# A change to a kernel

A Trainium2 kernel in Tile for eight cores. Each change is traced through the code before it is run; then its result is given, and at the end why.

## The inputs

From the reference program:

~~~python
kernel_name = 'mk_seq_preln_d1_jaxref_r4_00af31'
~~~

The reference program's inputs, by name, type and shape, before any split over the cores:

~~~text
L0_attn_x: bfloat16 [4, 2048, 256]
L0_attn_Wq: bfloat16 [256, 256]
L0_attn_bq: bfloat16 [256]
L0_attn_Wk: bfloat16 [256, 256]
L0_attn_bk: bfloat16 [256]
L0_attn_Wv: bfloat16 [256, 256]
L0_attn_bv: bfloat16 [256]
L0_attn_Wo: bfloat16 [256, 256]
L0_attn_bo: bfloat16 [256]
L0_ffn_W_r: bfloat16 [256, 256]
L0_ffn_W_k: bfloat16 [256, 256]
L0_ffn_W_v: bfloat16 [256, 256]
L0_ffn_mu_r: bfloat16 [256]
L0_ffn_mu_k: bfloat16 [256]
~~~

## The kernel

This version passes the check below. Lines that stand in the diff are not repeated here, as marked.

~~~python
# ... lines 1 to 3 stand in the diff
from concourse.masks import make_identity
F32 = mybir.dt.float32
BF16 = mybir.dt.bfloat16
ACT = mybir.ActivationFunctionType
ALU = mybir.AluOpType
# ... lines 9 to 18 stand in the diff
def input_shard_spec():
    return {"L0_attn_x": (("core_a", "core_b"), None, None)}
def kernel(tc, ins, outs):
    nc = tc.nc
    x = ins["L0_attn_x"]
# ... lines 24 to 93 stand in the diff
        xb = cst.tile([128, NT, E], F32, name="xb")
        wkT = cst.tile([128, 2, E], BF16, name="wkT")
        wvT = cst.tile([128, 2, E], BF16, name="wvT")
        woT = cst.tile([128, 2, E], BF16, name="woT")
        wrA = cst.tile([128, 2, E], BF16, name="wrA")
        wrB = cst.tile([128, 2, E], BF16, name="wrB")
        wkA = cst.tile([128, 2, E], BF16, name="wkA")
        wkB = cst.tile([128, 2, E], BF16, name="wkB")
        wv2 = cst.tile([128, 2, E], BF16, name="wv2")
        def wt_psum(w, bank):
            for ih in range(2):
                for oh in range(2):
                    nc.tensor.transpose(bank[:, ih * 256 + oh * 128: ih * 256 + oh * 128 + 128],
                                        wnat[w][:, oh, ih * 128:(ih + 1) * 128], ident[:])
            return bank[:, 0:512].rearrange("p (i o) -> p i o", i=2)
# ... lines 109 to 121 stand in the diff
        kT = cst.tile([128, 2, N], BF16, name="kT")
        qT = cst.tile([128, 2, 2, NT * NQ], BF16, name="qT")
        xnT = cst.tile([128, 2, N], BF16, name="xnT")
        xn_all = cst.tile([128, NB, E], BF16, name="xn_all")
# ... lines 126 to 147 stand in the diff
                    nc.tensor.matmul(bank[:, u * 256:(u + 1) * 256],
                                     lhsT=xnT[:, i, (kb + u) * 128:(kb + u + 1) * 128],
                                     rhs=wvT[:, i, :], start=(i == 0), stop=(i == 1))
            nc.vector.tensor_tensor(
                out=v_aug[:, kb:kb + 2, :, 0:16],
# ... lines 153 to 182 stand in the diff
        acc = {}
        stile = {}
        def emit_s(n):
            ch = chunks[n]
            s = stile[n] = ps_s.tile([128, 3, 512], F32, name="s", tag="s")
            for i in range(4):
                for u, (t, kq, h) in enumerate(ch):
                    G, j, e = h // 8, (h % 8) // 2, h % 2
                    kb = 4 * kq + i
                    nc.tensor.matmul(s[:, u, i * NQ:(i + 1) * NQ],
                                     lhsT=kT[32 * j:32 * j + 32, G, kb * 128:(kb + 1) * 128],
                                     rhs=qT[32 * j:32 * j + 32, e, G, t * NQ:(t + 1) * NQ],
                                     start=True, stop=True)
# ... lines 196 to 204 stand in the diff
                first = kq == 0 and h == HORDER[0]
                last = kq == 3 and h == HORDER[-1]
                if first:
                    acc[t] = ps_a.tile([128, 512], F32, name="acc", tag="acc")
                for i in range(4):
                    o = (u * 4 + i) * NQ
# ... lines 211 to 257 stand in the diff
                    for q, (wA, sh) in enumerate(((wkB, 0), (wkA, 1))):
                        for i in range(2):
                            nc.tensor.matmul(bk[:, o * NQ:(o + 1) * NQ], lhsT=wA[:, i, o * 128:(o + 1) * 128],
                                             rhs=yT[:, i, c0 - 1 + sh:c0 - 1 + sh + NQ],
                                             start=(q == 0 and i == 0), stop=(q == 1 and i == 1))
# ... lines 263 to 302 stand in the diff
            late.setdefault(n, []).append(f)
        def w_late(k):
            a = wt_psum(("L0_attn_Wo", "L0_ffn_W_r", "L0_ffn_W_k", "L0_ffn_W_v")[k], mbank(BF16))
# ... lines 306 to 328 stand in the diff
            a = wt_psum("L0_attn_Wq", wt[:, 1, :])
            for e in range(2):
                nc.scalar.mul(wq[:, :, e, :, :].rearrange("p i G (j e d) -> p i (G j) e d", e=2, d=16)[:, :, :, e, :],
# ... lines 332 to 421 stand in the diff
                    f()
            for n in sorted(late):
                for f in late[n]:
                    f()
~~~

## The check

Each version is built for the chip and then run in the instruction-level simulator with its race detector on. The run must end, and the outputs must be finite and agree with the reference within bounds. A version can fail by a data race, a semaphore race, a deadlock, NaN or inf, wrong values, a read of memory that it has not written, or a refusal by the build. The simulator fills memory that was never written with NaN and refuses most reads of bytes that still belong to an earlier tile. Tile gives a tile its slot at its first write; tiles of one tag take their slots in the order in which the code first writes them, while other ready work may be reordered; a deadlock over slots is found when the kernel is built.

## Change 1, to the kernel above

~~~diff
--- before.py
+++ after.py
@@ -1,3 +1,4 @@
+import contextlib
 import numpy as np
 import concourse.bass as bass
 from concourse import mybir
@@ -9,10 +10,9 @@
 AX = mybir.AxisListType
 E = 256
 H = 16
-D = 16
 N = 2048
-NQ = 114
-NT = 9
+NQ = 128
+NT = 8
 NB = 16
 HORDER = (0, 2, 4, 6, 1, 3, 5, 7, 8, 10, 12, 14, 9, 11, 13, 15)
 STAND_IN = 52.0
@@ -24,70 +24,75 @@
     out = outs[0]
     pid = nc.sync.partition_id()
     half = nc.sync.snap(pid % 2)
-    start = nc.sync.snap((pid % 2) * 1024)
-    other = nc.sync.snap(2047 - (pid % 2) * 1024)
-    import contextlib
+    own = nc.sync.snap((pid % 2) * 1024)
+    oth = nc.sync.snap(1024 - (pid % 2) * 1024)
+    halo = nc.sync.snap(2047 - (pid % 2) * 1024)
     with contextlib.ExitStack() as st:
         cst = st.enter_context(tc.tile_pool(name="cst", bufs=1))
         wk = st.enter_context(tc.tile_pool(name="wk", bufs=2))
         ps_s = st.enter_context(tc.psum_pool(name="ps_s", bufs=2))
         ps_a = st.enter_context(tc.psum_pool(name="ps_a", bufs=1))
         ps_m = st.enter_context(tc.psum_pool(name="ps_m", bufs=1))
+        nc.scalar.preload_act_table(ACT.Exp)
         x_sb = cst.tile([128, NB, E], BF16, name="x_sb")
-        xv = x[0, :, :].rearrange("(b p) f -> p b f", p=128)
-        xq = cst.tile([128, NT, E], BF16, name="xq")
         wnat = {}
         for w in ("L0_attn_Wk", "L0_attn_Wq", "L0_attn_Wv", "L0_attn_Wo", "L0_ffn_W_r", "L0_ffn_W_k", "L0_ffn_W_v"):
             wnat[w] = cst.tile([128, 2, E], BF16, name="n_" + w)
         def load_w(eng, w):
             eng.dma_start(out=wnat[w][:], in_=ins[w][:, :].rearrange("(o p) f -> p o f", p=128))
-        nc.sync.dma_start(out=x_sb[:, 0:2, :], in_=xv[:, 0:2, :])
-        nc.sync.dma_start(out=x_sb[:, 2:4, :], in_=xv[:, 2:4, :])
+        def load_x(b0, nb):
+            r0 = own + b0 * 128 if b0 < 8 else oth + (b0 - 8) * 128
+            nc.sync.dma_start(out=x_sb[:, b0:b0 + nb, :],
+                              in_=x[0, bass.ds(r0, nb * 128), :].rearrange("(b p) f -> p b f", p=128))
+        ident = cst.tile([128, 128], BF16, name="ident")
+        make_identity(nc, ident[:])
+        zt = cst.tile([128, 512], BF16, name="zt")
+        nc.vector.memset(zt[:], 0.0)
         load_w(nc.scalar, "L0_attn_Wk")
         load_w(nc.scalar, "L0_attn_Wq")
-        nc.sync.dma_start(out=xq[0:1, 0, :], in_=x[0, bass.ds(other, 1), :])
-        nc.sync.dma_start(out=xq[1:NQ, 0, :], in_=x[0, bass.ds(start, NQ - 1), :])
+        load_x(0, 2)
+        load_x(2, 2)
+        cols = cst.tile([128, 3, 2], BF16, name="cols")
+        def load_col(k, vn):
+            nc.gpsimd.dma_start(out=cols[:, k, :], in_=ins[vn][:].rearrange("(c p) -> p c", p=128),
+                                allow_slow_non_contiguous=True)
+        load_col(0, "L0_attn_bq")
+        chan = np.arange(128)
+        par = (chan // 16) % 2
+        hm = np.zeros((128, 2, 16), np.float32)
+        for g in range(2):
+            hm[chan, g, 8 * g + chan // 16] = 1.0
+        ptab = nc.inline_tensor(np.concatenate([np.stack([1 - par, par], 1), hm.reshape(128, 32)], 1).astype(np.float32),
+                                name="ptab")
+        pm = cst.tile([128, 34], F32, name="pm")
+        nc.gpsimd.dma_start(out=pm[:], in_=ptab[:, :])
+        hmask = pm[:, 2:34].rearrange("p (g h) -> p g h", g=2)
         load_w(nc.scalar, "L0_attn_Wv")
-        cols = cst.tile([128, 4, 2], BF16, name="cols")
-        for k, vn in enumerate(("L0_attn_bk", "L0_attn_bq", "L0_ffn_mu_r", "L0_ffn_mu_k")):
-            eng = nc.scalar if k < 1 else nc.gpsimd
-            eng.dma_start(out=cols[:, k, :], in_=ins[vn][:].rearrange("(c p) -> p c", p=128),
-                          allow_slow_non_contiguous=True)
-        par = (np.arange(128) // 16) % 2
-        ptab = nc.inline_tensor(np.stack([1 - par, par], 1).astype(np.float32), name="ptab")
-        pm = cst.tile([128, 2], F32, name="pm")
-        nc.gpsimd.dma_start(out=pm[:], in_=ptab[:, :])
-        nc.sync.dma_start(out=x_sb[:, 4:8, :], in_=xv[:, 4:8, :])
+        load_x(4, 4)
         bv_bc = cst.tile([128, E], BF16, name="bv_bc")
         bo_bc = cst.tile([128, E], BF16, name="bo_bc")
         nc.sync.dma_start(out=bv_bc[:], in_=ins["L0_attn_bv"][:].partition_broadcast(128))
-        nc.sync.dma_start(out=x_sb[:, 8:12, :], in_=xv[:, 8:12, :])
-        nc.sync.dma_start(out=x_sb[:, 12:16, :], in_=xv[:, 12:16, :])
-        nc.vector.memset(xq[:, NT - 1, :], 0.0)
-        nc.sync.dma_start(
-            out=xq[0:NQ, 1:8, :],
-            in_=x[0, bass.ds(start + 113, 7 * NQ), :].rearrange("(t p) f -> p t f", p=NQ))
-        nc.sync.dma_start(out=xq[0:113, 8, :], in_=x[0, bass.ds(start + 911, 113), :])
+        load_x(8, 4)
+        load_x(12, 4)
+        hx = cst.tile([1, E], BF16, name="hx")
+        nc.sync.dma_start(out=hx[:], in_=x[0, bass.ds(halo, 1), :])
         for w in ("L0_attn_Wo", "L0_ffn_W_r", "L0_ffn_W_k", "L0_ffn_W_v"):
             load_w(nc.sync, w)
         nc.sync.dma_start(out=bo_bc[:], in_=ins["L0_attn_bo"][:].partition_broadcast(128))
-        table = nc.inline_tensor(np.stack([np.zeros(128), np.ones(128)]).astype(np.float32), name="half_table")
-        halff = cst.tile([128, 1], F32, name="halff")
-        nc.sync.dma_start(out=halff[:], in_=table[bass.ds(half, 1), :].rearrange("o p -> p o"),
-                          allow_slow_non_contiguous=True)
-        nc.scalar.preload_act_table(ACT.Exp)
-        ident = cst.tile([128, 128], BF16, name="ident")
-        make_identity(nc, ident[:])
-        mhalf = cst.tile([128, 5], F32, name="mhalf")
+        table = nc.inline_tensor(np.array([[0.0], [1.0]], np.float32), name="half_table")
+        halff = cst.tile([1, 1], F32, name="halff")
+        nc.sync.dma_start(out=halff[:], in_=table[bass.ds(half, 1), :])
+        mhalf = cst.tile([128, 4], F32, name="mhalf")
         nc.gpsimd.memset(mhalf[:], -0.5)
         wq = cst.tile([128, 2, 2, 2, 128], BF16, name="wq")
-        nc.gpsimd.memset(wq[:], 0.0)
+        nc.vector.memset(wq[:], 0.0)
+        ones = cst.tile([128, 128], BF16, name="ones")
         v_aug = cst.tile([128, NB, H, 17], BF16, name="v_aug")
         rec_all = cst.tile([128, NT, H], F32, name="rec_all")
+        rec_h = cst.tile([128, 2], F32, name="rec_h")
         yT = cst.tile([128, 2, NT * NQ + 1], BF16, name="yT")
         NP = 4
-        pbuf = [cst.tile([128, 3 * 4 * NQ + 16], BF16, name=f"pbuf{i}") for i in range(NP)]
-        obs = [cst.tile([128, E], BF16, name=f"ob{t}") for t in range(NT)]
+        pbuf = [cst.tile([128, 3 * 512], BF16, name=f"pbuf{i}") for i in range(NP)]
         bias_q = cst.tile([128, 2, 2], F32, name="bias_q")
         mu = cst.tile([128, 2, 2], F32, name="mu")
         mu1 = cst.tile([128, 2, 2], F32, name="mu1")
@@ -109,13 +114,17 @@
         def mbank(dt):
             n = 512 if dt == F32 else 1024
             return ps_m.tile([128, n], dt, name="m", tag="m")
-        def ln_stats(src, npart, mv):
-            bs = wk.tile([128, 6], F32, name="bs", tag="bs", bufs=4)
+        def warm(dst, k):
+            for _ in range(k):
+                nc.tensor.matmul(dst, lhsT=zt[:, 0:128], rhs=zt[:, 0:dst.shape[-1]], start=True, stop=True)
+        def bn(src, npart=128, cnt=[0]):
+            cnt[0] += 1
+            bs = wk.tile([128, 6], F32, name="bs", tag="bs", bufs=8)
             nc.vector.bn_stats(out=bs[:npart], in_=src)
-            nc.vector.bn_aggr(out=mv, in_=bs[:npart])
-        def ln_rstd(mv, n, npart, rs):
-            ve = wk.tile([128, 5], F32, name="ve", tag="ve", bufs=4)
-            nc.vector.tensor_scalar(out=ve[:npart, :n], in0=mv, scalar1=1e-5, scalar2=None, op0=ALU.add)
+            return bs
+        def rstd(var, n, npart, rs):
+            ve = wk.tile([128, 4], F32, name="ve", tag="ve", bufs=4)
+            nc.vector.tensor_scalar(out=ve[:npart, :n], in0=var, scalar1=1e-5, scalar2=None, op0=ALU.add)
             nc.gpsimd.tensor_tensor(out=rs, in0=ve[:npart, :n], in1=mhalf[:npart, :n], op=ALU.pow)
         def ln_apply(dst, src, mean, rs):
             nc.vector.tensor_scalar(out=dst, in0=src, scalar1=mean, scalar2=rs, op0=ALU.subtract, op1=ALU.mult)
@@ -126,22 +135,43 @@
         mv_all = cst.tile([128, NB, 2], F32, name="mv_all")
         rs_all = cst.tile([128, NB], F32, name="rs_all")
         nmr = cst.tile([128, NB], F32, name="nmr")
-        def quad_tr(qd, bank):
-            for b in range(4):
+        bst = {}
+        def stats(b):
+            bst[b] = bn(x_sb[:, b, :])
+        def aggr(b):
+            nc.vector.bn_aggr(out=mv_all[:, b, :], in_=bst[b][:])
+        def blk_rstd(b0, n):
+            rstd(mv_all[:, b0:b0 + n, 1], n, 128, rs_all[:, b0:b0 + n])
+        def v_apply(b):
+            ln_apply(xn_all[:, b, :], x_sb[:, b, :], mv_all[:, b, 0:1], rs_all[:, b:b + 1])
+        def blk_nmr(b0, n):
+            sl = slice(b0, b0 + n)
+            nc.vector.scalar_tensor_tensor(out=nmr[:, sl], in0=mv_all[:, sl, 0], scalar=-1.0, in1=rs_all[:, sl],
+                                           op0=ALU.mult, op1=ALU.mult)
+        def p_apply(b):
+            nc.gpsimd.tensor_scalar(out=xn_all[:, b, :], in0=x_sb[:, b, :], scalar1=rs_all[:, b:b + 1],
+                                    scalar2=nmr[:, b:b + 1], op0=ALU.mult, op1=ALU.add)
+        def blk_tr(b0, n, bank, eng="dve"):
+            for b in range(n):
                 for i in range(2):
-                    nc.tensor.transpose(bank[:, i * 512 + b * 128: i * 512 + b * 128 + 128],
-                                        xn_all[:, 4 * qd + b, i * 128:(i + 1) * 128], ident[:])
-            nc.vector.tensor_copy(xnT[:, :, qd * 512:(qd + 1) * 512],
-                                  bank[:, :].rearrange("p (i c) -> p i c", i=2))
-        def quad_k(qd, G, bank, eng):
+                    nc.tensor.transpose(bank[:, i * n * 128 + b * 128: i * n * 128 + b * 128 + 128],
+                                        xn_all[:, b0 + b, i * 128:(i + 1) * 128], ident[:])
+            dst = xnT[:, :, b0 * 128:(b0 + n) * 128]
+            src = bank[:, 0:2 * n * 128].rearrange("p (i c) -> p i c", i=2)
+            if eng == "act":
+                nc.scalar.copy(dst, src)
+            else:
+                nc.vector.tensor_copy(dst, src)
+        def quad_k(qd, G, bank, split=False):
             for i in range(2):
                 nc.tensor.matmul(bank[:, 0:512], lhsT=wkT[:, i, G * 128:(G + 1) * 128],
                                  rhs=xnT[:, i, qd * 512:(qd + 1) * 512], start=(i == 0), stop=(i == 1))
             dst = kT[:, G, qd * 512:(qd + 1) * 512]
-            if eng == "act":
-                nc.scalar.activation(out=dst, in_=bank[:, 0:512], func=ACT.Identity, bias=cols[:, 0, G:G + 1])
+            if split:
+                nc.scalar.copy(dst[:, 0:256], bank[:, 0:256])
+                nc.vector.tensor_copy(dst[:, 256:512], bank[:, 256:512])
             else:
-                nc.vector.tensor_scalar(out=dst, in0=bank[:, 0:512], scalar1=cols[:, 0, G:G + 1], scalar2=None, op0=ALU.add)
+                nc.vector.tensor_copy(dst, bank[:, 0:512])
         def pair_v(kb, bank):
             for u in range(2):
                 for i in range(2):
@@ -153,30 +183,16 @@
                 in0=bank[:, 0:512].rearrange("p (u h d) -> p u h d", u=2, h=H),
                 in1=bv_bc[:, :].rearrange("p (h d) -> p h d", h=H).unsqueeze(1).to_broadcast([128, 2, H, 16]),
                 op=ALU.add)
-        mvq = cst.tile([128, NT, 2], F32, name="mvq")
-        rsq = cst.tile([128, NT], F32, name="rsq")
-        qtmp = {}
-        def q_apply(t):
-            xn = qtmp["xn"] = wk.tile([128, E], BF16, name="xnq", tag="xnq")
-            ln_apply(xn[:NQ, :], xq[:NQ, t, :], mvq[:NQ, t, 0:1], rsq[:NQ, t:t + 1])
-        def q_tr(t, bt):
-            xn = qtmp["xn"]
+        def q_mm(t, e, G, dst):
             for i in range(2):
-                nc.tensor.transpose(bt[:, i * 128:i * 128 + NQ], xn[:NQ, i * 128:(i + 1) * 128], ident[:NQ, :NQ])
-            qtmp["xqT"] = wk.tile([128, 2, NQ], BF16, name="xqT", tag="xqT")
-            nc.vector.tensor_copy(qtmp["xqT"][:], bt[:, 0:256].rearrange("p (i c) -> p i c", i=2)[:, :, 0:NQ])
-        def q_proj(t, bq):
-            xqT = qtmp["xqT"]
-            for e in range(2):
-                for G in range(2):
-                    o = (e * 2 + G) * NQ
-                    for i in range(2):
-                        nc.tensor.matmul(bq[:, o:o + NQ], lhsT=wq[:, i, e, G, :],
-                                         rhs=xqT[:, i, :], start=(i == 0), stop=(i == 1))
+                nc.tensor.matmul(dst, lhsT=wq[:, i, e, G, :], rhs=xnT[:, i, t * NQ:(t + 1) * NQ],
+                                 start=(i == 0), stop=(i == 1))
+        def q_proj(t, e, bq):
+            for G in range(2):
+                q_mm(t, e, G, bq[:, G * NQ:(G + 1) * NQ])
             nc.vector.tensor_tensor(
-                out=qT[:, :, :, t * NQ:(t + 1) * NQ],
-                in0=bq[:, 0:4 * NQ].rearrange("p (e g c) -> p e g c", e=2, g=2),
-                in1=bias_q[:, :, :].unsqueeze(3).to_broadcast([128, 2, 2, NQ]), op=ALU.add)
+                out=qT[:, e, :, t * NQ:(t + 1) * NQ], in0=bq[:, 0:2 * NQ].rearrange("p (g c) -> p g c", g=2),
+                in1=bias_q[:, e, :].unsqueeze(2).to_broadcast([128, 2, NQ]), op=ALU.add)
         units = [(t, kq, h) for t in range(NT) for kq in range(4) for h in HORDER]
         chunks = [units[i:i + 3] for i in range(0, len(units), 3)]
         NC = len(chunks)
@@ -196,9 +212,9 @@
         def emit_exp(n):
             p_ = pbuf[n % NP]
             nu = len(chunks[n])
-            nc.scalar.activation(out=p_[:, 0:nu * 4 * NQ].rearrange("p (u c) -> p u c", u=nu),
-                                 in_=stile[n][:, 0:nu, 0:4 * NQ], func=ACT.Exp, bias=-STAND_IN)
-        def emit_pv(n):
+            nc.scalar.activation(out=p_[:, 0:nu * 512], in_=stile[n][:, 0:nu, :].rearrange("p u c -> p (u c)"),
+                                 func=ACT.Exp, bias=-STAND_IN)
+        def emit_pv(n, extra):
             p_ = pbuf[n % NP]
             done = []
             for u, (t, kq, h) in enumerate(chunks[n]):
@@ -211,47 +227,52 @@
                     nc.tensor.matmul(acc[t][:, h * 17:(h + 1) * 17], lhsT=p_[:, o:o + 128],
                                      rhs=v_aug[:, 4 * kq + i, h, :], start=first and i == 0, stop=last and i == 3,
                                      skip_group_check=True)
+                if kq == 3 and h == HORDER[7]:
+                    normalise(t, 0)
                 if last:
+                    normalise(t, 1)
                     done.append(t)
-                    normalise(t)
+            if not done:
+                for _ in range(extra):
+                    nc.tensor.matmul(acc[t][:, 272:512], lhsT=zt[:, 0:128], rhs=zt[:, 0:240], start=False, stop=False,
+                                     skip_group_check=True)
             return done
         hs_ = {}
-        def normalise(t):
-            a3 = acc[t][:, 0:H * 17].rearrange("p (h c) -> p h c", h=H)
-            nc.vector.reciprocal(rec_all[:NQ, t, :], a3[:NQ, :, 16])
-            hs = hs_[t] = wk.tile([128, E], BF16, name="hs", tag="hs")
-            nc.vector.tensor_tensor(out=hs[:NQ, :].rearrange("p (h d) -> p h d", h=H), in0=a3[:NQ, :, 0:16],
-                                    in1=rec_all[:NQ, t, :].unsqueeze(2).to_broadcast([NQ, H, 16]), op=ALU.mult)
+        def normalise(t, G):
+            a3 = acc[t][:, 136 * G:136 * G + 136].rearrange("p (h c) -> p h c", h=8)
+            rec = rec_all[:, t, 8 * G:8 * G + 8]
+            nc.vector.reciprocal(rec, a3[:, :, 16])
+            hs = hs_[t, G] = wk.tile([128, 128], BF16, name=f"hs{G}", tag=f"hs{G}")
+            nc.vector.tensor_tensor(out=hs[:].rearrange("p (h d) -> p h d", h=8), in0=a3[:, :, 0:16],
+                                    in1=rec.unsqueeze(2).to_broadcast([128, 8, 16]), op=ALU.mult)
         def post(t):
             T = {}
             c0 = t * NQ + 1
-            def s1():
-                bt = mbank(BF16)
-                hs = hs_[t]
+            def s1(bt=None):
+                bt = bt or mbank(BF16)
+                hT = T["hT"] = wk.tile([128, 2, NQ], BF16, name="hT", tag="hT")
                 for i in range(2):
-                    nc.tensor.transpose(bt[:, i * 128:i * 128 + NQ], hs[:NQ, i * 128:(i + 1) * 128], ident[:NQ, :NQ])
-                hT = T["hT"] = wk.tile([128, 2, NQ], BF16, name="hT", tag="hT")
-                nc.vector.tensor_copy(hT[:], bt[:, 0:256].rearrange("p (i c) -> p i c", i=2)[:, :, 0:NQ])
+                    nc.tensor.transpose(bt[:, i * 128:i * 128 + NQ], hs_[t, i][:], ident[:])
+                nc.vector.tensor_copy(hT[:], bt[:, 0:256].rearrange("p (i c) -> p i c", i=2))
             def s2():
                 bo, hT = mbank(F32), T["hT"]
                 for i in range(2):
-                    nc.tensor.matmul(bo[:NQ, 0:256], lhsT=hT[:, i, :], rhs=woT[:, i, :], start=(i == 0), stop=(i == 1))
-                x1 = T["x1"] = wk.tile([128, E], F32, name="x1", tag="x1")
-                nc.vector.tensor_tensor(out=x1[:NQ, :], in0=bo[:NQ, 0:256], in1=xb[:NQ, t, :], op=ALU.add)
+                    nc.tensor.matmul(bo[:, 0:256], lhsT=hT[:, i, :], rhs=woT[:, i, :], start=(i == 0), stop=(i == 1))
+                x1 = T["x1"] = wk.tile([128, E], F32, name="x1", tag="x1", bufs=3)
+                nc.vector.tensor_tensor(out=x1[:], in0=bo[:, 0:256], in1=xb[:, t, :], op=ALU.add)
+                bs = bn(x1[:])
                 mv = T["mv"] = wk.tile([128, 2], F32, name="mv2", tag="mv2")
                 rs = T["rs"] = wk.tile([128, 1], F32, name="rs2", tag="rs2")
-                ln_stats(x1[:NQ, :], NQ, mv[:NQ, :])
-                ln_rstd(mv[:NQ, 1:2], 1, NQ, rs[:NQ, :])
+                nc.vector.bn_aggr(out=mv[:], in_=bs[:])
+                rstd(mv[:, 1:2], 1, 128, rs[:])
             def s3():
                 y = T["y"] = wk.tile([128, E], BF16, name="y", tag="y")
-                ln_apply(y[:NQ, :], T["x1"][:NQ, :], T["mv"][:NQ, 0:1], T["rs"][:NQ, 0:1])
+                ln_apply(y[:], T["x1"][:], T["mv"][:, 0:1], T["rs"][:, 0:1])
             def s4():
                 bt, y = mbank(BF16), T["y"]
                 for i in range(2):
-                    nc.tensor.transpose(bt[:, i * 128:i * 128 + NQ], y[:NQ, i * 128:(i + 1) * 128], ident[:NQ, :NQ])
-                nc.vector.tensor_copy(yT[:, :, c0:c0 + NQ], bt[:, 0:256].rearrange("p (i c) -> p i c", i=2)[:, :, 0:NQ])
-                if t == 0:
-                    nc.vector.tensor_scalar(out=yT[:, :, 1:2], in0=yT[:, :, 1:2], scalar1=halff[:], scalar2=None, op0=ALU.mult)
+                    nc.tensor.transpose(bt[:, i * 128:i * 128 + NQ], y[:, i * 128:(i + 1) * 128], ident[:])
+                nc.vector.tensor_copy(yT[:, :, c0:c0 + NQ], bt[:, 0:256].rearrange("p (i c) -> p i c", i=2))
             def s5():
                 bk = mbank(F32)
                 for o in range(2):
@@ -263,40 +284,98 @@
                 u_ = wk.tile([128, 2 * NQ], F32, name="u_", tag="u_")
                 nc.vector.tensor_scalar(out=u_[:], in0=bk[:, 0:2 * NQ], scalar1=0.0, scalar2=None, op0=ALU.max)
                 ka = T["ka"] = wk.tile([128, 2, NQ], BF16, name="ka", tag="ka")
-                nc.vector.scalar_tensor_tensor(out=ka[:].rearrange("p o c -> p (o c)"), in0=u_[:], scalar=0.5, in1=u_[:],
-                                               op0=ALU.mult, op1=ALU.mult)
+                nc.vector.tensor_tensor(out=ka[:].rearrange("p o c -> p (o c)"), in0=u_[:], in1=u_[:], op=ALU.mult)
             def s6():
                 br = T["br"] = mbank(F32)
                 for q, (wA, sh) in enumerate(((wrB, 0), (wrA, 1))):
                     for i in range(2):
-                        nc.tensor.matmul(br[:NQ, 0:256], lhsT=yT[:, i, c0 - 1 + sh:c0 - 1 + sh + NQ], rhs=wA[:, i, :],
+                        nc.tensor.matmul(br[:, 0:256], lhsT=yT[:, i, c0 - 1 + sh:c0 - 1 + sh + NQ], rhs=wA[:, i, :],
                                          start=(q == 0 and i == 0), stop=(q == 1 and i == 1))
             def s7():
                 th = T["th"] = wk.tile([128, E], F32, name="th", tag="th")
-                nc.scalar.activation(out=th[:NQ, :], in_=T["br"][:NQ, 0:256], func=ACT.Tanh, scale=0.5)
+                nc.scalar.activation(out=th[:], in_=T["br"][:, 0:256], func=ACT.Tanh, scale=0.5)
             def s8():
                 bv, ka = mbank(F32), T["ka"]
                 for o in range(2):
-                    nc.tensor.matmul(bv[:NQ, 0:256], lhsT=ka[:, o, :], rhs=wv2[:, o, :], start=(o == 0), stop=(o == 1))
+                    nc.tensor.matmul(bv[:, 0:256], lhsT=ka[:, o, :], rhs=wv2[:, o, :], start=(o == 0), stop=(o == 1))
                 mm = wk.tile([128, E], F32, name="mm", tag="mm")
-                nc.vector.scalar_tensor_tensor(out=mm[:NQ, :], in0=T["th"][:NQ, :], scalar=1.0, in1=bv[:NQ, 0:256],
+                nc.vector.scalar_tensor_tensor(out=mm[:], in0=T["th"][:], scalar=1.0, in1=bv[:, 0:256],
                                                op0=ALU.add, op1=ALU.mult)
-                ob = obs[t]
-                nc.vector.tensor_tensor(out=ob[:NQ, :], in0=mm[:NQ, :], in1=T["x1"][:NQ, :], op=ALU.add)
+                ob = T["ob"] = cst.tile([128, E], BF16, name=f"ob{t}")
+                nc.vector.tensor_tensor(out=ob[:], in0=mm[:], in1=T["x1"][:], op=ALU.add)
             def s9():
-                ob = obs[t]
+                ob = T["ob"]
                 ev = cst.tile([128, 8, E], BF16, name=f"ev{t}")
                 with tc.collective(replica_groups=[list(range(8))], shared_outs=[ev[:]], sems=1) as cc:
                     (recv,) = cc.sems
                     inc = cc.remote_dma_broadcast_einops(ev[:], ob[:], remote_sem=recv, repeat="R p f -> S p R f")
                     cc.wait_inc(recv, inc, acquire=[ev[:]])
                 ov = out[:, :, :].rearrange("b n f -> (b n) f").rearrange("(r n) f -> n r f", r=8)
-                if t == 0:
-                    nc.sync.dma_start(out=ov[0:NQ - 1], in_=ev[1:NQ])
-                else:
-                    nr = NQ if t < NT - 1 else NQ - 1
-                    nc.sync.dma_start(out=ov[t * NQ - 1:t * NQ - 1 + nr], in_=ev[0:nr])
-            return [(1, s1), (2, s2), (4, s3), (5, s4), (6, s5), (7, s6), (8, s7), (10, s8), (11, s9)]
+                nc.sync.dma_start(out=ov[t * NQ:(t + 1) * NQ], in_=ev[:])
+            d = 10 if t == 0 else 0
+            return [(1, s1), (2, s2), (4, s3), (5, s4), (6 + d, s5), (8 + d, s6), (9 + d, s7), (10 + d, s8), (11 + d, s9)]
+        X = {}
+        def h_q():
+            b = mbank(F32)
+            for G in range(2):
+                for e in range(2):
+                    for i in range(2):
+                        nc.tensor.matmul(b[:, G:G + 1], lhsT=wq[:, i, e, G, :], rhs=xnT[:, i, N - 1:N],
+                                         start=(e == 0 and i == 0), stop=(e == 1 and i == 1))
+            qh = wk.tile([128, 2], F32, name="qh", tag="qh", bufs=1)
+            nc.vector.scalar_tensor_tensor(out=qh[:], in0=cols[:, 0, :], scalar=4.0, in1=b[:, 0:2], op0=ALU.mult, op1=ALU.add)
+            X["qd"] = wk.tile([128, 2, 8], BF16, name="qd", tag="qd", bufs=1)
+            for G in range(2):
+                nc.vector.tensor_scalar(out=X["qd"][:, G, :], in0=hmask[:, G, 8 * G:8 * G + 8], scalar1=qh[:, G:G + 1],
+                                        scalar2=None, op0=ALU.mult)
+        def h_s():
+            b = X["s"] = mbank(F32)
+            for kb in range(NB):
+                for G in range(2):
+                    nc.tensor.matmul(b[:, kb * 16 + G * 8:kb * 16 + G * 8 + 8], lhsT=kT[:, G, kb * 128:(kb + 1) * 128],
+                                     rhs=X["qd"][:, G, :], start=True, stop=True)
+        def h_exp():
+            X["p"] = wk.tile([128, NB, H], BF16, name="ph", tag="ph", bufs=1)
+            nc.scalar.activation(out=X["p"][:].rearrange("p k h -> p (k h)"), in_=X["s"][:, 0:256], func=ACT.Exp,
+                                 bias=-STAND_IN)
+        def h_pv():
+            b = X["o"] = mbank(F32)
+            for c in range(3):
+                for kb in range(NB):
+                    lhs = ones[:] if c == 2 else v_aug[:, kb, 8 * c:8 * c + 8, 0:16]
+                    nc.tensor.matmul(b[:, c * 16:(c + 1) * 16], lhsT=lhs, rhs=X["p"][:, kb, :],
+                                     start=(kb == 0), stop=(kb == NB - 1))
+            nd = wk.tile([128, 2, 2, 16], F32, name="nd", tag="nd", bufs=1)
+            nc.vector.tensor_tensor(out=nd[:, 0], in0=b[:, 0:32].rearrange("p (g h) -> p g h", g=2), in1=hmask, op=ALU.mult)
+            nc.vector.tensor_tensor(out=nd[:, 1], in0=b[:, 32:48].unsqueeze(1).to_broadcast([128, 2, 16]), in1=hmask,
+                                    op=ALU.mult)
+            nr = wk.tile([128, 2, 2], F32, name="nr", tag="nr", bufs=1)
+            nc.vector.tensor_reduce(out=nr[:], in_=nd[:], axis=AX.X, op=ALU.add)
+            nc.vector.reciprocal(rec_h[:], nr[:, 1, :])
+            X["h"] = wk.tile([128, 2], BF16, name="hh", tag="hh", bufs=1)
+            nc.vector.tensor_tensor(out=X["h"][:], in0=nr[:, 0, :], in1=rec_h[:], op=ALU.mult)
+        def h_o():
+            b = mbank(F32)
+            for i in range(2):
+                nc.tensor.matmul(b[0:1, 0:256], lhsT=X["h"][:, i:i + 1], rhs=woT[:, i, :], start=(i == 0), stop=(i == 1))
+            x1 = X["x1"] = wk.tile([1, E], F32, name="x1h", tag="x1h", bufs=1)
+            nc.vector.tensor_tensor(out=x1[:], in0=b[0:1, 0:256], in1=bo_bc[0:1, :], op=ALU.add)
+            nc.vector.tensor_tensor(out=x1[:], in0=x1[:], in1=hx[:], op=ALU.add)
+            bs = bn(x1[:], 1)
+            mv = X["mv"] = wk.tile([1, 2], F32, name="mvh", tag="mvh", bufs=1)
+            rs = X["rs"] = wk.tile([1, 1], F32, name="rsh", tag="rsh", bufs=1)
+            nc.vector.bn_aggr(out=mv[:], in_=bs[0:1])
+            rstd(mv[:, 1:2], 1, 1, rs[:])
+        def h_y():
+            y = X["y"] = wk.tile([1, E], BF16, name="yh", tag="yh", bufs=1)
+            ln_apply(y[:], X["x1"][:], X["mv"][:, 0:1], X["rs"][:, 0:1])
+            X["m"] = wk.tile([1, 1], BF16, name="hf", tag="hf", bufs=1)
+            nc.vector.tensor_copy(X["m"][:], halff[:])
+        def h_t():
+            b = mbank(F32)
+            for i in range(2):
+                nc.tensor.matmul(b[:, i:i + 1], lhsT=X["y"][:, i * 128:(i + 1) * 128], rhs=X["m"][:], start=True, stop=True)
+            nc.vector.tensor_copy(yT[:, :, 0:1], b[:, 0:2].unsqueeze(2))
         ET = mybir.EngineType
         late = {}
         def later(n, f):
@@ -306,23 +385,25 @@
             if k == 0:
                 nc.vector.tensor_copy(woT[:], a)
             elif k == 3:
-                nc.vector.tensor_copy(wv2[:], a)
+                nc.vector.tensor_scalar(out=wv2[:], in0=a, scalar1=0.5, scalar2=None, op0=ALU.mult)
             else:
                 A, B = ((wrA, wrB), (wkA, wkB))[k - 1]
                 for i in range(2):
                     nc.vector.tensor_scalar(out=A[:, i, :], in0=a[:, i, :], scalar1=mu[:, k - 1, i:i + 1], scalar2=None, op0=ALU.mult)
                     nc.vector.tensor_scalar(out=B[:, i, :], in0=a[:, i, :], scalar1=mu1[:, k - 1, i:i + 1], scalar2=None, op0=ALU.mult)
-        def pool_apply(b):
-            nc.gpsimd.tensor_scalar(out=xn_all[:, b, :], in0=x_sb[:, b, :], scalar1=rs_all[:, b:b + 1],
-                                    scalar2=nmr[:, b:b + 1], op0=ALU.mult, op1=ALU.add)
         with tc.manual_schedule(engines={ET.PE, ET.Activation, ET.DVE, ET.Pool}):
-            rsc = cst.tile([128, 5], F32, name="rsc")
-            mvc = cst.tile([128, 5, 2], F32, name="mvc")
-            nc.vector.memset(mvc[:], 1.0)
-            for b in range(4):
-                ln_stats(x_sb[:, b, :], 128, mvc[:, b, :])
-            ln_stats(xq[:NQ, 0, :], NQ, mvc[:NQ, 4, :])
-            ln_rstd(mvc[:, :, 1], 5, 128, rsc[:])
+            wmt = ps_m.tile([128, 512], F32, name="m", tag="m")
+            warm(wmt[:], 8)
+            for b in range(2):
+                stats(b)
+            for b in range(2):
+                aggr(b)
+            blk_rstd(0, 2)
+            for b in range(2, 4):
+                stats(b)
+            for b in range(2, 4):
+                aggr(b)
+            blk_rstd(2, 2)
             wt = ps_s.tile([128, 3, 1024], BF16, name="wt", tag="s")
             a = wt_psum("L0_attn_Wk", wt[:, 0, :])
             nc.scalar.copy(wkT[:], a)
@@ -332,90 +413,94 @@
                               a.rearrange("p i (m e d) -> p i m e d", e=2, d=16)[:, :, :, e, :], 4.0)
             a = wt_psum("L0_attn_Wv", wt[:, 2, :])
             nc.scalar.copy(wvT[:], a)
+            warm(wmt[:], 6)
+            for b in range(2):
+                v_apply(b)
+            stats(4)
+            for b in range(2, 4):
+                v_apply(b)
+            r0 = ps_s.tile([128, 3, 1024], BF16, name="r0", tag="s")
+            blk_tr(0, 2, r0[:, 0, :], "act")
+            for e in range(2):
+                nc.vector.tensor_scalar(out=bias_q[:, e, :], in0=cols[:, 0, :], scalar1=pm[:, e:e + 1], scalar2=4.0,
+                                        op0=ALU.mult, op1=ALU.mult)
+            blk_tr(2, 2, r0[:, 1, :], "dve")
+            bq = ps_a.tile([128, 512], F32, name="bq", tag="acc")
+            for e in range(2):
+                for G in range(2):
+                    q_mm(0, e, G, bq[:, (2 * e + G) * NQ:(2 * e + G + 1) * NQ])
+            nc.vector.tensor_scalar(out=qT[:, 0, 0, 0:NQ], in0=bq[:, 0:NQ], scalar1=bias_q[:, 0, 0:1], scalar2=None, op0=ALU.add)
+            r1 = ps_s.tile([128, 3, 512], F32, name="r1", tag="s")
+            quad_k(0, 0, r1[:, 0, :], split=True)
+            emit_s(0)
+            nc.vector.tensor_tensor(
+                out=qT[:, 1, :, 0:NQ], in0=bq[:, 2 * NQ:4 * NQ].rearrange("p (g c) -> p g c", g=2),
+                in1=bias_q[:, 1, :].unsqueeze(2).to_broadcast([128, 2, NQ]), op=ALU.add)
+            nc.vector.tensor_scalar(out=qT[:, 0, 1, 0:NQ], in0=bq[:, NQ:2 * NQ], scalar1=bias_q[:, 0, 1:2], scalar2=None, op0=ALU.add)
+            nc.gpsimd.memset(v_aug[:, :, :, 16:17], 1.0)
+            for b in range(5, 8):
+                stats(b)
             for b in range(4, 8):
-                ln_stats(x_sb[:, b, :], 128, mv_all[:, b, :])
-            for e in range(2):
-                nc.vector.tensor_scalar(out=bias_q[:, e, :], in0=cols[:, 1, :], scalar1=pm[:, e:e + 1], scalar2=4.0,
-                                        op0=ALU.mult, op1=ALU.mult)
-            for b in range(4):
-                ln_apply(xn_all[:, b, :], x_sb[:, b, :], mvc[:, b, 0:1], rsc[:, b:b + 1])
-            nc.vector.tensor_copy(mvq[:NQ, 0, :], mvc[:NQ, 4, :])
-            nc.vector.tensor_copy(rsq[:NQ, 0:1], rsc[:NQ, 4:5])
-            q_apply(0)
-            quad_tr(0, mbank(BF16))
-            r1 = ps_s.tile([128, 3, 512], F32, name="r1", tag="s")
-            bt0 = ps_a.tile([128, 1024], BF16, name="bt0", tag="acc")
-            q_tr(0, bt0)
-            quad_k(0, 0, r1[:, 0, :], "act")
-            q_proj(0, r1[:, 2, :])
-            quad_k(0, 1, r1[:, 1, :], "act")
-            nc.gpsimd.memset(v_aug[:, :, :, 16:17], 1.0)
-            for p_ in pbuf:
-                nc.gpsimd.memset(p_[:, 3 * 4 * NQ:], 0.0)
-            def quad_rs(qd):
-                ve = wk.tile([128, 5], F32, name="ve", tag="ve", bufs=4)
-                sl = slice(4 * qd, 4 * qd + 4)
-                nc.vector.tensor_scalar(out=ve[:, :4], in0=mv_all[:, sl, 1], scalar1=1e-5, scalar2=None, op0=ALU.add)
-                nc.gpsimd.tensor_tensor(out=rs_all[:, sl], in0=ve[:, :4], in1=mhalf[:, :4], op=ALU.pow)
-            def quad_nmr(qd):
-                sl = slice(4 * qd, 4 * qd + 4)
-                nc.vector.scalar_tensor_tensor(out=nmr[:, sl], in0=mv_all[:, sl, 0], scalar=-1.0, in1=rs_all[:, sl],
-                                               op0=ALU.mult, op1=ALU.mult)
-                for b in range(4 * qd, 4 * qd + 4):
-                    pool_apply(b)
-            quad_rs(1)
-            quad_nmr(1)
-            emit_s(0)
+                aggr(b)
+            blk_rstd(4, 4)
+            quad_k(0, 1, mbank(F32))
             pair_v(0, mbank(F32))
             pair_v(2, mbank(F32))
-            for b in range(8, 16):
-                ln_stats(x_sb[:, b, :], 128, mv_all[:, b, :])
-            quad_rs(2)
-            quad_rs(3)
+            blk_nmr(4, 4)
+            for b in range(4, 8):
+                p_apply(b)
+            def st_pair(b):
+                for k in range(2):
+                    stats(b + k)
+                for k in range(2):
+                    aggr(b + k)
+            def prep(qd):
+                b0 = 4 * qd
+                blk_nmr(b0, 4)
+                for b in range(b0, b0 + 4):
+                    p_apply(b)
             def misc_consts():
-                nc.gpsimd.memset(rec_all[:], 1.0)
-                nc.gpsimd.memset(yT[:, :, 0:1], 0.0)
-                for o_ in obs:
-                    nc.gpsimd.memset(o_[:], 0.0)
-                nc.vector.tensor_copy(mu[:], cols[:, 2:4, :])
+                nc.gpsimd.memset(ones[:], 1.0)
+                nc.vector.tensor_copy(mu[:], cols[:, 1:3, :])
                 nc.vector.tensor_scalar(out=mu1[:], in0=mu[:], scalar1=-1.0, scalar2=1.0, op0=ALU.mult, op1=ALU.add)
-                for t in range(NT):
-                    nc.gpsimd.tensor_tensor(out=xb[:NQ, t, :], in0=xq[:NQ, t, :], in1=bo_bc[:NQ, :], op=ALU.add)
-            def q_lnstats():
-                for t in range(1, NT):
-                    ln_stats(xq[:NQ, t, :], NQ, mvq[:NQ, t, :])
-                veq = wk.tile([128, NT], F32, name="veq", tag="veq", bufs=1)
-                mh = cst.tile([128, NT], F32, name="mh")
-                nc.gpsimd.memset(mh[:], -0.5)
-                nc.vector.tensor_scalar(out=veq[:NQ, 1:NT], in0=mvq[:NQ, 1:NT, 1], scalar1=1e-5, scalar2=None, op0=ALU.add)
-                nc.gpsimd.tensor_tensor(out=rsq[:NQ, 1:NT], in0=veq[:NQ, 1:NT], in1=mh[:NQ, 1:NT], op=ALU.pow)
-            n0 = 0
+            def xb_add(t):
+                nc.gpsimd.tensor_tensor(out=xb[:, t, :], in0=x_sb[:, t, :], in1=bo_bc[:], op=ALU.add)
+            n0 = 1
             for qd in range(1, 4):
-                if qd > 1:
-                    later(n0 - 2, lambda qd=qd: quad_nmr(qd))
-                later(n0, lambda qd=qd: quad_tr(qd, mbank(BF16)))
-                later(n0 + 1, lambda qd=qd: quad_k(qd, 0, mbank(F32), "dve"))
-                later(n0 + 2, lambda qd=qd: quad_k(qd, 1, mbank(F32), "dve"))
+                later(n0, lambda qd=qd: blk_tr(4 * qd, 4, mbank(BF16)))
+                later(n0 + 1, lambda qd=qd: quad_k(qd, 0, mbank(F32)))
+                later(n0 + 2, lambda qd=qd: quad_k(qd, 1, mbank(F32)))
                 later(n0 + 3, lambda qd=qd: pair_v(4 * qd, mbank(F32)))
                 later(n0 + 4, lambda qd=qd: pair_v(4 * qd + 2, mbank(F32)))
                 n0 += 5
-            later(8, q_lnstats)
-            later(11, misc_consts)
-            for k in range(4):
-                later((15, 18, 19, 20)[k], lambda k=k: w_late(k))
+            later(1, lambda: st_pair(8))
+            later(2, lambda: st_pair(10))
+            later(2, lambda: blk_rstd(8, 4))
+            later(3, lambda: prep(2))
+            later(5, lambda: st_pair(12))
+            later(6, lambda: st_pair(14))
+            later(6, lambda: blk_rstd(12, 4))
+            later(8, lambda: prep(3))
+            later(10, lambda: load_col(1, "L0_ffn_mu_r"))
+            later(10, lambda: load_col(2, "L0_ffn_mu_k"))
+            later(13, misc_consts)
+            for t in range(NT):
+                later(14 + t, lambda t=t: xb_add(t))
             for t in range(1, NT):
                 b0 = (64 * (t - 1)) // 3
-                k0 = 15 if t > 1 else 16
-                later(b0 + k0 - 1, lambda t=t: q_apply(t))
-                later(b0 + k0, lambda t=t: q_tr(t, mbank(BF16)))
-                later(b0 + k0 + 1, lambda t=t: q_proj(t, mbank(F32)))
+                for e in range(2):
+                    later(b0 + 17 + e, lambda t=t, e=e: q_proj(t, e, mbank(F32)))
+            for k, n in enumerate((16, 25, 28, 30)):
+                later(n, lambda k=k: w_late(k))
+            for n, f in ((19, h_q), (20, h_s), (21, h_exp), (22, h_pv), (26, h_o), (27, h_y), (29, h_t)):
+                later(n, f)
             for n in range(NC + 1):
                 if n < NC:
                     emit_exp(n)
                 if n + 1 < NC:
                     emit_s(n + 1)
                 if n > 0:
-                    for t in emit_pv(n - 1):
+                    for t in emit_pv(n - 1, 2 if n in late else 3):
                         for k, f in post(t):
                             later(n + k, f)
                 for f in late.pop(n, []):
~~~

### Trace

1. The hunks in order.
   - Imports and sizes: `contextlib` moves up, `D` goes, `NQ = 128`, `NT = 8`.
   - Loads: registers `own`, `oth`, `halo`; `x_sb` holds own rows in blocks 0-7 and the other half in 8-15. `xq` goes; `zt`, `hx`, `pm` [128,34] and `ones` come; `cols` has three columns, two loaded late; `halff` is [1,1].
   - Helpers: `warm`, `bn`, `rstd`; split statistics; `blk_tr`, `quad_k` without key bias and with `split`; `q_proj` per `e` from `xnT`.
   - Loop body: exp over 512 columns, `extra` matmuls into `acc[t][:, 272:512]`, `normalise(t, G)` per half.
   - `post`: `x1` gets three slots, `ob` becomes a `cst` tile made in `s8`, a delay of 10 for t=0; the 0.5 moves into `wv2`.
   - New halo chain `h_q` to `h_t`, fills `yT[:, :, 0:1]`.
   - Prologue and `later` numbers rewritten on tags `s`, `acc`, `m`.

2. Row order. Half 0: `own`=0, `oth`=1024, `halo`=2047. Half 1: `own`=1024, `oth`=0, `halo`=1023. Block 15's last row is 2047 or 1023, the row of `hx`, so `xnT[:, i, N - 1:N]` and `hx` agree. Every t runs kq 0..3, so all keys enter each sum and their order does not matter.

3. Does dropping `L0_attn_bk` change values? It adds q·bk, equal for all keys of one query, to every score, and the division by the 17th column cancels it. Only the fixed shift of 52 sees a different range; bk's size is not printed, and nothing shows it near the exp limits.

4. PSUM space: `ps_s` 2×3 banks, `ps_a` 1, `ps_m` 1, eight in all. Tag `s` goes `wt`, `r0`, `r1`, then `s(0)` in `r0`'s slot and `s(1)` in `r1`'s. `r0`'s readers are the ACT and DVE copies in `blk_tr`, both issued before `emit_s(0)`. `bq` holds `acc`; its last DVE reader is issued before any `emit_pv`.

5. `quad_k(0, 0, ..., split=True)` has ACT read columns 0:256 and DVE 256:512 of one bank. Is this a collision? The Trainium skill's PSUM page says two engines reading one bank and quadrant do collide. Both accesses are to tile `r1` in one bank, and Tile orders same-bank pairs of engines within a tensor; the same covers `normalise` beside matmuls. Closed.

6. First trips. Chunk 0 is heads 0,2,4, all G=0, e=0. `emit_s(0)` reads `qT[..., 0, 0, 0:128]` and `kT` G=0, 0:512, both written just above. Chunk 1 (6,1,3) needs e=1, G=0, written before the loop. Chunk 2 (5,7,8) needs kT G=1 from `quad_k(0, 1, mbank(F32))` and qT e=0 G=1, both earlier.

7. Later keys. kq=1 starts in chunk 5, issued at n=4; kT comes at n=2,3 and v at 4,5, before `emit_pv(5)` at n=6. kq=2: chunk 10 issued at 9; statistics at 1,2, `prep(2)` at 3, transpose at 6, kT at 7,8, v at 9,10. kq=3: chunk 16 issued at 15; `prep(3)` at 8, transpose 11, kT 12,13, v 14,15.

8. Later queries. t=1 first appears in chunk 21, issued at n=20; `q_proj` at 17,18. t=2: chunk 42 issued at 41, projected at 38,39. t=7: chunk 149 issued at 148, projected at 145,146.

9. Tag `m`, one slot: does a tile live across another's first write? `br` (s6) is read by s7 one trip later, and `X["s"]` by `h_exp`. For t=0, done at n=22, s6 is n=40 and s7 n=41; `q_proj` sits at 38,39 and s8 at 42. For t=1, done at 43, s6 and s7 are 51,52, and the next `q_proj` is at 59. `h_s` and `h_exp` at 20,21 have only `xb_add` beside them. `wmt` is last touched before `quad_k(0, 1, mbank(F32))`. No cycle.

10. `extra`: the first matmul of a t has `start=True` and clears the bits of the bank; zero writes at 272:512 then overwrite, later adding zero. 272+240=512 fits. On a chunk that ends a t (21: units 63,64,65) `done` is not empty, so none is issued.

11. `normalise(t, 0)` fires at kq=3, head `HORDER[7]`=7; the first eight of HORDER are heads 0..7, so columns 0:136 are complete. It reads while the bank's group continues without a stop. The skill's PSUM page states that a synchronised mid-group read is allowed, and the matmuls carry `skip_group_check=True`. Later matmuls touch columns 136 up.

12. `pbuf`: o reaches 11·128=1408, plus 128 is 1536, the width. The last chunk (170) has two units, exp writes 1024 columns, and pv reads exactly those.

13. Halo. `h_q` sums e=0 and e=1 for the full query; `qd` masks it to heads 8G..8G+7. `h_s` writes 256 columns, all read by `h_exp`. In `h_pv` the lhsT is `v_aug[:, kb, 8c:8c+8, 0:16]`, 128 weights in a strided two-dimension pattern, legal as an SBUF operand. Output is [128,16] per c, three sequential groups in disjoint columns; `ones` is set at 13. Mask and reduction pick head 8g+chan//16. Each DVE op has at most one PSUM input.

14. `h_o` output is [1,256]; `woT` came at 16. `h_t` multiplies by `halff` through a K=1 bf16 matmul and writes column 0 of `yT` at 29. s5 of t=0 runs at 38, after s4 at 27, and reads columns 0..127; `wkA` came at 28, `wrA` at 25, `wv2` at 30. `mu` stems from misc_consts at 13, after the loads issued at 10.

15. Factors: ka lost 0.5, `wv2` gained it. Output rows t·128 to (t+1)·128 cover 1024 per core; `ob` and `ev` are full. `xb_add(0)` at 14 precedes s2 at 24. `x1(0)` lives to 42 with three slots, and x1(1) begins at 45.

16. Removed `pbuf` tails, `obs` memsets and `rec_all` memset: all those places are now fully written with 128 rows. `mhalf` width 4 covers every n≤4. Statistics keep at most a few `bs` tiles live of eight. SBUF use does not grow.

17. Weighed: no printed line gives a fault. The riskiest access is the mid-group read in `normalise(t, 0)`, closed by the head order, the same-bank ordering and `skip_group_check=True`; next the strided lhsT in `h_pv`. A pass is forecast.

Verdict before the run: it passes the check (chance of passing: 76 in 100).

### Result

The version was refused by the build.

~~~text
AssertionError: matmul: the stationary operand (lhsT) lowers to [[4352, 128], [17, 8], [1, 16]], which must be a [K, M] pattern with exactly one free dimension (got 3 dims including the partition dim); slice or rearrange lhsT so its free dims merge (the compiler back end: "RHS AP can only have one free dimension")
~~~

## Trying a fix

Steps 13 and 17 met this operand, `v_aug[:, kb, 8 * c:8 * c + 8, 0:16]` in `h_pv`, and passed it as legal. The message prints how it lowers: partition step 4352 = 16·16·17 with count 128, then eight heads at step 17, then sixteen elements at step 1. A head of `v_aug` is 17 wide because of its column of ones, so 8 and 16 cannot merge into 128, and this stationary operand may have only one free dimension. Taking the ones along would merge, but gives 136 columns, above 128. The new line `lhs = ...` set the refusal off. A repair can supply V with heads packed at step 16. A packed copy keeps the halo arithmetic and the 17-wide layout that `emit_pv` needs. The other printed `lhsT` operands each have one free dimension.

~~~diff
--- before.py
+++ after.py
@@ -331,4 +331,6 @@
         def h_s():
             b = X["s"] = mbank(F32)
+            X["v"] = wk.tile([128, NB, E], BF16, name="vh", tag="vh", bufs=1)
+            nc.gpsimd.tensor_copy(X["v"][:].rearrange("p k (h d) -> p k h d", d=16), v_aug[:, :, :, 0:16])
             for kb in range(NB):
                 for G in range(2):
@@ -343,5 +345,5 @@
             for c in range(3):
                 for kb in range(NB):
-                    lhs = ones[:] if c == 2 else v_aug[:, kb, 8 * c:8 * c + 8, 0:16]
+                    lhs = ones[:] if c == 2 else X["v"][:, kb, 128 * c:128 * c + 128]
                     nc.tensor.matmul(b[:, c * 16:(c + 1) * 16], lhsT=lhs, rhs=X["p"][:, kb, :],
                                      start=(kb == 0), stop=(kb == NB - 1))
~~~

The new slice is 128 adjacent elements, one free dimension, in the same order 16·head+d as before. The copy is issued at n=20, after the last `pair_v` at 15 and before `h_pv` at 22, and touches SBUF only. It adds 8 KiB per partition to roughly 145 KiB by the printed tiles, under about 208 KiB. The remaining risk is a fault the refusal hid, such as the mid-group read in `normalise(t, 0)` or the rest of the halo chain, so a pass is likely but not sure. Chance of passing: 72 in 100.

The patched version passed the check.

The pass confirms that the packed copy `vh` as stationary operand cures the fault, and that the halo chain with it gives values within the bounds; the patched version was not run on a chip. It keeps all of the change and adds 8 KiB per partition and one Pool copy, on which `h_pv` waits. `pair_v` could write the packed layout as a second output instead. That placement was not tried.

## Why change 1 failed

The deciding rule comes from the build: outside DoubleRow mode, the free dimensions of a stationary operand must merge into one, which two dimensions like the heads and elements here do only when the outer step equals the inner step times the inner count. Before the change the padded layout was safe because `v_aug` was only a moving operand, one head of 17 adjacent elements at a time, in `emit_pv`. The weights there were slices of `p_`, a single run. The packed tile restores that property for the halo.

On a chip. The build refuses this version, so no program exists and nothing reaches a chip.

The trace in hindsight. Step 13 stood on the right line and closed it wrongly: "128 weights in a strided two-dimension pattern, legal as an SBUF operand". It counted the weights and the memory but assumed, with no rule cited, that `lhsT` may have two free dimensions.

The printed code gave a warning: the other `lhsT` operands, such as `p_[:, o:o + 128]`, the `xnT[:, i, ...]` slices in `pair_v` and `kT[32 * j:32 * j + 32, G, ...]`, each have a single contiguous free run. The new line was the first to make a slice of the padded `v_aug` stationary.

Step 17 named this operand second among its risks, but offered nothing to close it; its "no printed line gives a fault" was false, since the `lhs = ...` line is printed. Step 14 is short by one column, without effect: with `sh` 0 and 1, s5 of t=0 reads columns 0 to 128 of `yT`, and s4 writes column 128. Step 13's mask arithmetic stayed in the patched version, which passed, and so did the mid-group read that step 11 allowed.

To carry over. When a change gives a matmul outside DoubleRow mode a new stationary operand, a slice of a padded tile above all, write out its [step, count] pairs and check that the free dimensions merge into one; here a head step of 17 over runs of 16 does not.
